# A change to a kernel

A Trainium2 kernel in raw Bass. Each change is traced through the code before it is run; then its result is given, and at the end why.

## The inputs

From the reference program:

~~~python
kernel_name = 'mk_vit_tower_cls_d1_tok_img768_r4_e47f2f'
~~~

The reference program's inputs, by name, type and shape:

~~~text
x: float32 [8, 3, 64, 64]
cls_tok: float32 [1, 1, 192]
L0_tok_W0: float32 [64, 48]
L0_tok_b0: float32 [64]
L0_tok_W1: float32 [64, 192]
L0_tok_b1: float32 [64]
L0_tok_W2: float32 [64, 768]
L0_tok_b2: float32 [64]
L0_tok_Wf: float32 [192, 192]
L0_tok_bf: float32 [192]
L0_tok_idx0: int32 [4096]
L0_tok_idx1: int32 [1024]
L0_tok_idx2: int32 [256]
L0_attn_A_real: float32 [192, 64]
L0_attn_A_imag: float32 [192, 64]
L0_attn_B_mat: float32 [192, 64]
L0_attn_C_mat: float32 [192, 64]
L0_attn_log_delta: float32 [192]
L0_ffn_w_fc: float32 [192, 6144]
L0_ffn_w_proj: float32 [6144, 192]
L0_ffn_w_gate: float32 [192, 8]
~~~

## The kernel

This version passes the check below. Parts that the changes do not touch are left out, as marked.

~~~python
import numpy as np
from contextlib import ExitStack
import concourse.bass as bass
from concourse import mybir
F32 = mybir.dt.float32
BF16 = mybir.dt.bfloat16
F16 = mybir.dt.float16
I32 = mybir.dt.int32
U32 = mybir.dt.uint32
ALU = mybir.AluOpType
ACT = mybir.ActivationFunctionType
AX = mybir.AxisListType
P = 128
B, CH, IMG = 8, 3, 64
D = 192
EMB = 64
GP = 16
# ... lines 18 to 20 left out
NS = 64
# ... lines 22 to 27 left out
assert ROW2 + 16 == P
# ... lines 29 to 31 left out
H, NE = 768, 8
HT = H // P
TILES = 2 * B + 1
ROWS = B * L
NBLK = (2 * ROWS + NE * (P - 1)) // P
XW = D + NE
WC = 1024
# ... lines 39 to 49 stand in the diff
TWO_PI = 6.2831845
LOWEST = -3.0e38
assert NBLK == 40 and NBLK % 8 == 0
HALF_ROWS = 1024
assert ROWS - HALF_ROWS < 2048
XS_RING, O_RING = 5, 6
_WIDTHS = [("ident", P), ("ltri", P), ("iota_s", P), ("iota_b", NBLK), ("off", 6), ("ids", 2 * TILES),
           ("valid", TILES), ("ew", NE), ("eidx", NE), ("sgn", B * TA), ("cmask", CG), ("regroup", P), ("row0", B), ("half0", B), ("ones", B), ("strips", B), ("row_no", 2), ("steps", TB), ("lead", 2)]
COL = {}
# ... lines 59 to 63 left out
def shape_constants():
# ... lines 65 to 68 left out
    put("ident", np.eye(P))
    put("ltri", p[:, None] < p[None, :])
    put("iota_s", p[None, :])
    put("iota_b", np.arange(NBLK)[None, :])
    low = (p < NS)[:, None]
    put("off", np.where(low, [[0.25, 0.25, 0.5, 0.25, 0.0, 0.25]], [[0.0, 0.5, 0.75, 0.25, 0.0, 0.0]]))
    rows = np.zeros((P, TILES), np.int64)
    valid = np.ones((P, TILES))
# ... lines 77 to 93 left out
    put("row0", (p == 0)[:, None] * np.ones((1, B)))
    put("half0", (p < NS)[:, None] * np.ones((1, B)))
    put("ones", np.ones((1, B)))
    put("steps", np.arange(TB)[None, :])
    put("lead", TWO_PI * np.where(low, [[0.25, 0.5]], [[0.5, 0.75]]))
# ... lines 99 to 109 left out
    for at, n in ((0, 64), (ROW2, 16)):
# ... lines 111 to 121 left out
    def inc(self, ins):
        ins.then_inc(self.s, 1)
        self.n += 1
# ... lines 125 to 129 left out
def bc(ap, axis, n):
    v = ap.unsqueeze(axis)
    shape = list(v.shape)
    shape[axis] = n
    return v.broadcast_to(shape)
def vit_layer(nc, t, out):
    with ExitStack() as ctx:
        def sb(name, shape, dt=F32):
            return ctx.enter_context(nc.sbuf_tensor(name, shape, dt))
        def sem(name):
            return ctx.enter_context(nc.semaphore(name))
        x_rows = nc.dram_tensor("x_rows", [ROWS, XW], F32, kind="Internal").ap()
        out_rows = out.rearrange("b l d -> (b l) d")
        cst = sb("cst", [P, NCONST])
        C = {n: cst[:, a:b] for n, (a, b) in COL.items()}
        ident = C["ident"]
# ... lines 146 to 177 left out
        ident16 = sb("ident16", [P, P], F16)
        ohb16 = sb("ohb16", [P, TILES + 1, NE], BF16)
        ltri16 = sb("ltri16", [P, P], BF16)
        ones16 = sb("ones16", [P, P], BF16)
# ... lines 182 to 184 left out
        blk_f = sb("blk_f", [P, 2 * TILES], F16)
        slt_f = sb("slt_f", [P, 2 * TILES], F16)
        blk_t = sb("blk_t", [P, 2 * TILES])
        blk_e = sb("blk_e", [P, NBLK])
        blk_ei = sb("blk_ei", [P, NBLK], I32)
        idx_f = sb("idx_f", [P, NBLK])
        idx = sb("idx", [P, NBLK], I32)
        blk_si = sb("blk_si", [P, NBLK], I32)
        blk_units = sb("blk_units", [P, NBLK], I32)
        late = sb("late", [P, NBLK])
        gsel = sb("gsel", [P, 2, NE])
        gate = sb("gate", [P, XS_RING])
        pick_consts = stats[:, :, :].rearrange("p k n -> p (k n)").bitcast(F16)
        ids16 = pick_consts[:, 0:2 * TILES]
        wsc_i = wsc[:, :].bitcast(I32)
        w_scale, fc_back, h_scale, out_back = wsc[:, 9:11], wsc[:, 11:12], wsc[:, 12:13], wsc[:, 13:14]
        def view(base, at, shape):
            n = int(np.prod(shape[1:]))
            v = base[0:shape[0], at:at + n]
            names = "abcd"[:len(shape) - 1]
            if len(names) > 1:
                v = v.rearrange(f"p ({' '.join(names)}) -> p {' '.join(names)}",
                                **{c: s for c, s in zip(names[1:], shape[2:])})
            return v, at + n
        u, _ = view(uroom, 0, [P, 2, B, D])
        h, _ = view(hroom, 0, [P, 2, B, D])
        byb1, at = view(hroom, B * D, [P, B, 8, 12])
        byb0, at = view(hroom, at, [P, 2, B, GP * CH])
        assert at <= 2 * B * D
        w2, _ = view(uroom, 0, [48, GP, EMB])
        wroom = sb("wroom", [P, 2 * N_FC + N_PJ])
        fc16 = wroom[:, 0:2 * N_FC].bitcast(F16)
        pj16 = wroom[:, 2 * N_FC:].bitcast(F16)
        ytab, at = view(wroom, 0, [P, 2, D, TB])
        ye, at = view(wroom, at, [P, D, TB])
        kd, at = view(wroom, at, [P, NG // 4, TA])
        kt_sb, at = view(wroom, at, [P, NG // 4, 2, 16])
        pick2, at = view(wroom, at, [P, 2, 2 * P])
        assert at <= N_FC
        fwd_k, at = view(wroom, N_FC, [P, 2, NFFT])
        t2, at = view(wroom, at, [48, 2, B, P])
        xe_ab, at = view(wroom, at, [P, 2, XP, D])
        assert at <= 2 * N_FC
        xtab, at = view(wroom, 2 * N_FC, [P, TA, D])
        xe_cd, at = view(wroom, at, [P, 2, XP, D])
        assert at <= 2 * N_FC + NE * HT * D
        xe = [xe_ab[:, 0], xe_ab[:, 1], xe_cd[:, 0], xe_cd[:, 1]]
        LAST_AT = 2 * P + 8
        SROOM = 15936
        sroom = sb("sroom", [P, SROOM])
        sm, at = view(sroom, 0, [P, 14, D])
        ssm, at = view(sroom, at, [P, 5, D])
        trig1, at = view(sroom, at, [P, 3, D])
        scr_f, at = view(sroom, at, [P, XP * D])
        px2, at = view(sroom, at, [P, 2, B * 48])
        raw1, at = view(sroom, at, [P, 8, B * 12])
        raw0, at = view(sroom, at, [P, 2, GP * B * 3])
        t1, at = view(sroom, at, [96, B, P])
        y1t, at = view(sroom, at, [EMB, B, 64])
        y2t, at = view(sroom, at, [EMB, B, P - ROW0])
        zt, at = view(sroom, at, [P, B, D])
        tok, at = view(sroom, at, [P, B, L])
        wf0, at = view(sroom, at, [EMB + 1, D])
        z_shared, at = view(sroom, at, [P, D])
        cls_row, at = view(sroom, at, [1, D])
        assert at <= SROOM, at
        yhat, at = view(sroom, 0, [P, KT, B, D])
# ... lines 252 to 260 stand in the diff
        x_last, at = view(sroom, at, [B, D])
        o_sb, _ = view(sroom, prod_at + 6144, [P, O_RING, D])
        unit_ab, at = view(sroom, at, [P, 2 * H])
        k0u, at = view(sroom, at, [B, 2, D])
        assert at <= SROOM, at
        xr_f, at = view(sroom, prod_at, [P, TILES * XW])
        xr = xr_f.rearrange("p (k w) -> p k w", w=XW)
        xr16 = xr_f.bitcast(F16).rearrange("p (k w) -> p k w", w=2 * XW)
        assert at <= prod_at + TILES * XW
        ohs_f, at = view(sroom, 0, [P, TILES * P])
        ohs = ohs_f.bitcast(F16).rearrange("p (n s k) -> p n s k", n=2, k=TILES)
        ohb_f, at = view(sroom, at, [P, TILES * NBLK])
        ohb = ohb_f.bitcast(F16).rearrange("p (n s k) -> p n s k", n=2, k=TILES)
        mvb_f, at = view(sroom, at, [P, TILES * NBLK])
        mvb = mvb_f.bitcast(F16).rearrange("p (n s k) -> p n s k", n=2, k=TILES)
        iota_f, _ = view(sroom, prod_at + 6144, [P, TILES * P // 2])
        iota16 = iota_f.bitcast(F16).rearrange("p (s k) -> p s k", k=TILES)
        picks_end = at
        gsel_e, at = view(sroom, picks_end, [P, NBLK, NE])
        ge_t, at = view(sroom, at, [P, NBLK, NE])
        xs_f, at = view(sroom, at, [P, XS_RING * XW])
        xs = xs_f.rearrange("p (k w) -> p k w", w=XW)
        xs16 = xs_f.bitcast(F16).rearrange("p (k w) -> p k w", w=2 * XW)
        assert at <= prod_at
        hs, at = view(sroom, 0, [P, 2, H])
        x3_f, at = view(sroom, at, [P, 3 * P])
        x3 = x3_f.bitcast(F16).rearrange("p (k w) -> p k w", k=2)
        hh_f, at = view(sroom, at, [P, H])
        hh = hh_f.bitcast(F16).rearrange("p (k w) -> p k w", k=2)
        hl_f, at = view(sroom, at, [P, H])
        hl = hl_f.bitcast(F16).rearrange("p (k w) -> p k w", k=2)
        assert at <= picks_end
# ... lines 293 to 295 left out
        def unit_buffer(n):
            room, kind = UNIT_ROOM[n // 3], n % 3
            if room == 0:
                return unit_ab[:, kind * H:(kind + 1) * H] if kind < 2 else stage_flat[:, 0:HT * D]
            base = uroom if room == 1 else hroom
            return base[:, kind * H:(kind + 1) * H] if kind < 2 else base[:, 2 * H:2 * H + HT * D]
        def unit_parts(n):
            e, kind = n // 3, n % 3
            if kind < 2:
                at = 2 * N_FC * kind + e * H
# ... lines 306 to 311 stand in the diff
            return 16 * (1 + (n % 3 == 1)) * sum(UNIT_ROOM[e] == UNIT_ROOM[n // 3] for e in range(n // 3 + 1))
        def x_tiles(c):
            if c == B // 2:
                return x_last[:, :], xr16[0:B, 2 * B, :]
            return (xp[:, c % 2].rearrange("p (l b) w -> p l b w", l=2),
# ... lines 317 to 320 left out
        ps = ctx.enter_context(nc.psum_tensor("ps", [P, 8, 512], F32))
        pf = ps[:, :, :].rearrange("p k n -> p (k n)")
        x3_ps = ps[:, 4, 0:3 * P // 2].bitcast(F16)
        pick2_ready, px2_in, id2_in = sem("pick2_ready"), sem("px2_in"), sem("id2_in")
        id1_in, id0_in = sem("id1_in"), sem("id0_in")
        ssm_in, const_in, tokw_in = sem("ssm_in"), sem("const_in"), sem("tokw_in")
        four_in, bound_taken = sem("four_in"), sem("bound_taken")
        trace_ready, squares_ps, squares_sb, nmr_ready = (sem("trace_ready"), sem("squares_ps"), sem("squares_sb"),
                                                          sem("nmr_ready"))
        expert_here = sem("expert_here")
# ... lines 331 to 337 stand in the diff
        byb1_ready, byb0_ready = sem("byb1_ready"), sem("byb0_ready")
        raw0_in = [sem("raw0a_in"), sem("raw0b_in")]
        vec_own = sem("vec_own")
        edge_zero = sem("edge_zero")
        abs_ready, e_ready, w_ready, ln_ready = sem("abs_ready"), sem("e_ready"), sem("w_ready"), sem("ln_ready")
# ... lines 343 to 360 left out
        y_ps, h2_ready, x_ready = sem("y_ps"), sem("h2_ready"), sem("x_ready")
# ... lines 362 to 364 left out
        strip_ps, strip_sb, lg_ready = sem("strip_ps"), sem("strip_sb"), sem("lg_ready")
# ... lines 366 to 371 left out
        base_out, x_out = sem("base_out"), sem("x_out")
        xs_clear, start_ready = sem("xs_clear"), sem("start_ready")
        landed, turn_taken = sem("landed"), sem("turn_taken")
        row_in = [sem(f"row_in{i}") for i in range(O_RING)]
        xs_in = [sem(f"xs_in{i}") for i in range(XS_RING)]
# ... lines 377 to 382 left out
        ROOTS = ["half"] + [("first", c) for c in range(B // 2)] + ["last"] + [("both", c) for c in range(B // 2)] + ["last"]
# ... lines 384 to 387 left out
        def root_tiles(a, n):
            if ROOTS[n] == "half":
# ... lines 390 to 392 left out
            part, c = ROOTS[n]
            if part == "first":
# ... lines 395 to 397 left out
        marks = {}
        @block.sync
        def _(sp):
            sp.dma_start(id1[:, :], t["id1"]).then_inc(id1_in, 16)
            sp.dma_start(id0[:, :], t["id0"]).then_inc(id0_in, 16)
            for n, name in enumerate(("a_real", "a_imag", "b_mat", "c_mat")):
                for half in range(2):
                    sp.dma_start(ssm[NS * half:NS * half + NS, n, :], t[name]).then_inc(rates_in if n < 2 else ssm_in, 16)
# ... lines 406 to 421 left out
            for rows in (slice(0, ROW0), slice(ROW2, P)):
# ... lines 423 to 435 left out
            def unit_loads_of(e, kinds=range(3)):
                at = e * H
                for n in [3 * e + kind for kind in kinds]:
                    before = [m for m in range(e) if UNIT_ROOM[m] == UNIT_ROOM[e]]
                    if before:
                        sp.wait_ge(piece_low, 3 * before[-1] + n % 3 + 1)
                    if n % 3 == 0:
                        sp.dma_start(unit_buffer(n), t["w_fc"][0:P, at:at + H]).then_inc(unit_in(n), 16)
                    elif n % 3 == 1:
                        for k in range(2):
                            sp.dma_start(unit_buffer(n)[D2 * k:D2 * k + D2], t["w_fc"][P:D, at:at + H]).then_inc(unit_in(n), 16)
                    else:
                        sp.dma_start(unit_buffer(n), t["w_proj"][:, e * HT * D:(e + 1) * HT * D]).then_inc(unit_in(n), 16)
            sp.wait_ge(bound_taken, 2 * BOUND_PIECES)
            sp.wait_ge(h_sb, 9)
            unit_loads_of(0)
            unit_loads_of(1)
            sp.wait_ge(uhat_ps, B)
            unit_loads_of(2)
            sp.wait_ge(h2_ready, B)
            sp.wait_ge(h2last_ready, 1)
# ... lines 457 to 473 stand in the diff
                sp.wait_ge(row_in[i % O_RING], 16 * (i // O_RING + 1))
                sp.sem_inc(landed, 1)
        @block.gpsimd
        def _(pool):
            nc.gpsimd.memset(y2t[:, :, :], 0.0).then_inc(edge_zero, 1)
# ... lines 479 to 486 left out
            for half in range(2):
                for g in range(GP):
                    nc.gpsimd.indirect_dma_start(
                        raw0[:, half, g * B * 3:(g + 1) * B * 3], None, t["px0"], bass.IndirectOffsetOnAxis(
                            ap=id0[:, half * GP + g:half * GP + g + 1].bitcast(U32), axis=0)).then_inc(raw0_in[half], 16)
# ... lines 492 to 509 left out
            def gather(i):
                r = i % XS_RING
                nc.gpsimd.indirect_dma_start(xs[:, r, :], None, x_rows, bass.IndirectOffsetOnAxis(
                    ap=idx[:, i:i + 1].bitcast(U32), axis=0), bounds_check=ROWS - 1,
                    oob_is_err=False).then_inc(xs_in[r], 16)
            def scatter(i):
                pool.wait_ge(landed, pool.value_load(blk_si[0:1, i:i + 1], min_val=1, max_val=NBLK + 1))
# ... lines 517 to 522 left out
            pool.wait_ge(xs_clear, 1)
            pool.wait_ge(x_out, 48)
            for i in range(XS_RING):
                gather(i)
            pool.wait_ge(start_ready, 1)
            for i in range(NBLK):
                scatter(i)
                if i + XS_RING < NBLK:
                    pool.wait_ge(gate_seen, 2 * i + 2)
                    gather(i + XS_RING)
            pool.wait_ge(landed, NBLK + 1)
        @block.scalar
        def _(act):
# ... lines 536 to 540 left out
            nc.scalar.activation(sm[:, 1], sm[:, 0], ACT.Exp, scale=-1.0).then_inc(e_ready, 1)
# ... lines 542 to 545 left out
            nc.scalar.activation(sm[:, 12], rate, ACT.Exp, scale=float(NT)).then_inc(env1_ready, 1)
            for b in range(TB):
                ins = nc.scalar.activation(ye[:, :, b], rate, ACT.Exp, scale=float(b))
            ins.then_inc(yenv_ready, 1)
            def xenvelopes():
                for a in range(TA):
                    ins = nc.scalar.activation(xtab[:, a], rate, ACT.Exp, scale=float(TB * a))
                    if a % XP == XP - 1:
                        ins.then_inc(xenv_ready, 1)
            def xsines(k):
                act.wait_ge(xfrac_ready, k + 1)
                nc.scalar.activation(xe[k], xe[k], ACT.Sin, scale=TWO_PI).then_inc(xsin_ready, 1)
            def xturns(k):
                for a in range(XP):
                    ins = nc.scalar.activation(xe[k][:, a], turn, ACT.Identity, scale=float(TB * (k * XP + a)),
                                               bias=C["off"][:, 0:1])
                ins.then_inc(xturn_ready, 1)
            def level1_patches():
                act.wait_ge(raw1_in, 16 * 8)
                nc.scalar.activation(byb1, raw1.rearrange("p g (b c) -> p b g c", b=B),
                                     ACT.Copy).then_inc(byb1_ready, 1)
            def level2():
# ... lines 568 to 573 left out
                nc.scalar.activation(t1.rearrange("p b s -> p (b s)"), pf[0:96, 2048:3072], ACT.Copy).then_inc(t1_sb, 1)
# ... lines 575 to 578 left out
            def level12_fused():
                act.wait_ge(z_ps, 1)
                nc.scalar.activation(zt[0:ROW0].rearrange("p (g b) d -> p g (b d)", b=2), ps[0:ROW0, 0:4, 0:2 * D],
                                     ACT.Copy).then_inc(z_sb, 1)
            def by_image(half):
                act.wait_ge(raw0_in[half], 16 * GP)
                nc.scalar.activation(byb0[:, half].rearrange("p b (g c) -> p b g c", g=GP),
                                     raw0[:, half].rearrange("p (g b c) -> p b g c", g=GP, b=B),
                                     ACT.Copy).then_inc(byb0_ready, 1)
            def turned(half, b0, b1):
                act.wait_ge(t0_ps, 1 + half + b0 // 2)
                at = 256 * b0 if half else 2048
                nc.scalar.activation(tok[ROW0:ROW2, b0:b1, 1 + P * half:1 + P * half + P],
                                     pf[ROW0:ROW2, at:at + (b1 - b0) * P].rearrange("p (b s) -> p b s", b=b1 - b0),
                                     ACT.Copy).then_inc(t0_sb, 1)
            def last_column():
                act.wait_ge(t0_sb, 1 + B // 2)
                nc.scalar.activation(last_col[ROW0:ROW2, :, :].rearrange("p b c -> p (b c)")[:, 0:B * B:B + 1],
                                     tok[ROW0:ROW2, :, NT], ACT.Copy).then_inc(last_ready, 1)
            def khat_inputs():
                act.wait_ge(kt_ps, 1)
                nc.scalar.activation(kt_sb.rearrange("p g b c -> p (g b c)"), ps[:, 6, 0:2 * D],
                                     ACT.Copy).then_inc(kt_ready, 1)
            def khat_copies():
                act.wait_ge(khat_ps, 1)
                nc.scalar.activation(khat[:, :, :].rearrange("p (x y) d -> p x (y d)", x=2), ps[:, 4:6, 0:2 * D], ACT.Copy)
                nc.scalar.activation(k0[:, :, :].rearrange("p k d -> p (k d)"), ps[0:B, 6, 0:2 * D],
                                     ACT.Copy).then_inc(khat_ready, 1)
            def fused(half):
                for c in range(4):
                    act.wait_ge(h_ps, 4 * half + c + 1)
                    ins = nc.scalar.activation(h[:, half, 2 * c:2 * c + 2, :].rearrange("p b d -> p (b d)"),
                                               ps[:, c, 0:2 * D], ACT.Copy)
                    ins.then_inc(h_sb if half else h_copied, 1)
                if half == 0:
                    act.wait_ge(h_copied, B // 2)
                    nc.scalar.activation(h[0:1, 0], bc(cls_row[:, :], 1, B), ACT.Copy).then_inc(h_sb, 4)
# ... lines 616 to 620 left out
            nc.scalar.activation(t2.rearrange("p q b s -> p (q b s)"), pf[0:48, 0:2048], ACT.Copy).then_inc(t2_sb, 1)
# ... lines 622 to 625 left out
            nc.scalar.activation(trig1[:, :], trig1[:, :], ACT.Sin, scale=TWO_PI).then_inc(sin1_ready, 1)
            for k in range(2):
                act.wait_ge(yfrac_ready, k + 1)
                nc.scalar.activation(ytab[:, k], ytab[:, k], ACT.Sin, scale=-TWO_PI, bias=C["lead"][:, k:k + 1]).then_inc(ysin_ready, 1)
# ... lines 630 to 646 left out
            def high_parts(*units):
                for n in units:
                    act.wait_ge(unit_in(n), unit_loads(n))
                    high, _, scale = unit_parts(n)
                    nc.scalar.activation(high, unit_buffer(n), ACT.Copy, scale=scale).then_inc(piece_high, 1)
            def first_norm(c):
                act.wait_ge(nmr_ready, c)
                for lt in range(2):
                    for b in (2 * c, 2 * c + 1):
                        j = 8 * lt + b
                        ins = nc.scalar.activation(u[:, lt, b], h[:, lt, b], ACT.Identity, scale=rstd[:, j:j + 1],
                                                   bias=nmr[:, j:j + 1])
                ins.then_inc(u_ready, 1)
            def second_norm(c):
# ... lines 661 to 663 left out
                for lt in range(2):
                    for m in range(2):
                        j = 8 * lt + 2 * c + m
                        nc.scalar.activation(xp[:, c % 2, 2 * lt + m, :], h[:, lt, 2 * c + m], ACT.Identity,
                                             scale=rstd[:, j:j + 1], bias=nmr[:, j:j + 1]).then_inc(x_ready, 1)
                x_high(c)
            def x_high(k):
                if k < B // 2:
                    act.wait_ge(x_ready, 4 * k + 4)
# ... lines 673 to 675 left out
                nc.scalar.activation(parts[..., 0:D], whole, ACT.Copy).then_inc(xhigh_ready, 1)
            def x_turned(c):
                act.wait_ge(xt_ps, c + 1)
                nc.scalar.activation(xt[:, 0, :], ps[:, x_bank(c), :], ACT.Copy)
                nc.scalar.activation(xt[0:D2, 1, :], ps[0:D2, x_bank(c) + 1, :], ACT.Copy).then_inc(xt_sb, 1)
            def strips(c):
                act.wait_ge(strip_ps, c + 1)
                nc.scalar.activation(lgt, ps[:, x_bank(c), 0:P], ACT.Copy).then_inc(strip_sb, 1)
            first_norm(1)
            act.wait_ge(u00_ps, 1)
            nc.scalar.activation(k0u[:, 1], ps[0:B, 5, 0:D], ACT.Copy).then_inc(u00_ready, 1)
            first_norm(2)
            act.wait_ge(h_ps, B + 1)
            nc.scalar.activation(h_last[:, :], ps[0:B, 7, LAST_AT:LAST_AT + D], ACT.Copy).then_inc(h_sb, 1)
            first_norm(3)
            act.wait_ge(scale_ready, 1)
            high_parts(0, 1, 2)
# ... lines 693 to 696 left out
            high_parts(3, 4, 5)
# ... lines 698 to 701 left out
            nc.scalar.activation(last_parts, ps[:, 2, 0:D], ACT.Copy).then_inc(parts_sb, 1)
            x_turned(2)
            second_norm(3)
            strips(2)
            x_turned(3)
            act.wait_ge(xt_ps, B // 2 + 1)
            nc.scalar.activation(xt_last[:, 0], ps[:, 2, 0:B], ACT.Copy)
# ... lines 709 to 720 stand in the diff
                                     ACT.Gelu_apprx_tanh, scale=fc_back).then_inc(hs_ready, 1)
                high_parts(*units_beside(i)[0:1])
                act.wait_ge(ht_ps, i + 1)
                nc.scalar.activation(hh[:, par].rearrange("p (k n) -> p k n", k=2), ps[:, 2:4, 0:H // 2], ACT.Copy, scale=h_scale).then_inc(hh_ready, 1)
                high_parts(*units_beside(i)[1:2])
            for i in range(NBLK):
                gelu(i, i % 2)
        @block.vector
        def _(dve):
            own = Chain(dve, vec_own)
# ... lines 731 to 762 left out
            def whole_turns(bank, n, m):
                return pf[:, 512 * bank:512 * bank + n * m].rearrange("p (a b) -> p a b", b=m)
            def turns(dst, steps, offset):
                return own.inc(v.tensor_scalar(dst, turn, float(steps), C["off"][:, offset:offset + 1], ALU.mult, ALU.add))
# ... lines 767 to 769 left out
            own.inc(v.tensor_scalar(pick2[:, 0], scr_f[:, 0:2 * P], C["row_no"][:, 0:1], None, ALU.is_equal))
            v.tensor_scalar(pick2[:, 1], scr_f[:, 0:2 * P], C["row_no"][:, 1:2], None, ALU.is_equal).then_inc(pick2_ready, 1)
# ... lines 772 to 777 left out
            own.link(v.tensor_tensor(y_turns, bc(turn, 2, TB), bc(C["steps"], 1, D), ALU.mult))
            for k in range(2):
                whole = whole_turns(4, D, TB)
                own.link(v.tensor_scalar(whole, y_turns, C["off"][:, 1 + k:2 + k], MAGIC, ALU.add, ALU.add))
# ... lines 782 to 784 left out
            def part(k):
# ... lines 786 to 794 left out
            for k in range(TA // XP):
                part(k)
# ... lines 797 to 811 left out
            for k in range(2):
                own.inc(v.tensor_tensor(ytab[:, k], ytab[:, k], bc(sm[:, 3 + k], 2, TB), ALU.mult))
# ... lines 814 to 820 left out
            def root(what):
                n = roots[0]
                assert ROOTS[n] == what
# ... lines 824 to 833 left out
            v.tensor_tensor(zt[ROW0:P].rearrange("p (g b) d -> p g b d", b=2),
                            ps[ROW0:P, 0:4, 0:2 * D].rearrange("p g (b d) -> p g b d", b=2),
                            bc(bc(z_shared[ROW0:P, :], 1, 2), 1, 4), ALU.add).then_inc(z_sb, 1)
# ... lines 837 to 849 left out
            for c in range(1, CG - 1):
                own.link(v.scalar_tensor_tensor(out=kd, in0=k_all[:, :, :, c], scalar=C["cmask"][:, c:c + 1], in1=kd,
                                                op0=ALU.mult, op1=ALU.add))
            v.scalar_tensor_tensor(out=kd, in0=k_all[:, :, :, CG - 1], scalar=C["cmask"][:, CG - 1:CG], in1=kd,
                                   op0=ALU.mult, op1=ALU.add).then_inc(ksb_ready, 1)
            def first_stats(c):
# ... lines 856 to 862 left out
                return root(("first", c))
# ... lines 864 to 869 left out
            def first_norm(c, n):
                dve.wait_ge(rstd_ready, n + 1)
                for half in range(2):
                    for b in (2 * c, 2 * c + 1):
                        ins = norm(8 * half + b, P, h[:, half, b], u[:, half, b])
# ... lines 875 to 885 left out
            def low_parts(*units):
                for n in units:
                    dve.wait_ge(piece_high, n + 1)
                    high, low, scale = unit_parts(n)
                    v.scalar_tensor_tensor(out=low, in0=unit_buffer(n), scalar=scale, in1=high, op0=ALU.mult,
                                           op1=ALU.subtract).then_inc(piece_low, 1)
            def traces():
                dve.wait_ge(bound_taken, 2 * BOUND_PIECES)
                diag = rt[:, :, :, :].rearrange("p a k e -> p (a k e)")[:, 0:2 * P].rearrange("p (w n) -> p w n", w=2)
                own.link(v.tensor_tensor(diag, ps[:, 7, 0:2 * P].rearrange("p (w n) -> p w n", w=2), bc(ident, 1, 2), ALU.mult))
                v.tensor_reduce(squares[:, :], diag, AX.X, ALU.add).then_inc(trace_ready, 1)
                own.inc(v.tensor_copy(ident16[:, :], ident))
                own.inc(v.tensor_copy(ltri16[:, :], C["ltri"]))
                own.inc(v.memset(ones16[:, :], 1.0))
                own.inc(v.memset(ohb16[:, TILES], 0.0))
            def scales():
# ... lines 902 to 914 left out
                v.tensor_scalar(wsc_i[:, 9:14], wsc_i[:, 2:7], 23, None, ALU.arith_shift_left).then_inc(scale_ready, 1)
            def products(c, f):
# ... lines 917 to 919 left out
                kr, ki = (bc(khat[:, 2 * k + f], 1, 2) for k in range(2))
# ... lines 921 to 944 left out
            def pair_logits(c):
                dve.wait_ge(logit_ps, c + 1)
                v.tensor_copy(lg[:, 0:2 * B].rearrange("p (l b) e -> p l b e", l=2)[:, :, 2 * c:2 * c + 2, :],
                              ps[:, x_bank(c) + 1, 0:P].rearrange("p (l b e) -> p l b e", l=2, b=2)[..., 0:NE]).then_inc(lg_ready, 1)
# ... lines 949 to 962 left out
            mean_times_root(1, n1, nmr_ready)
            traces()
            dve.wait_ge(khat_ready, 1)
            products(0, 0)
            mean_times_root(2, n2, nmr_ready)
# ... lines 968 to 973 stand in the diff
            first_norm_last()
            low_parts(0, 1, 2)
            n0 = second_stats(0)
            products(2, 0)
            mean_times_root(0, n0, norm_ready)
# ... lines 979 to 983 left out
            n2 = second_stats(2)
            pair_logits(0)
            mean_times_root(2, n2, norm_ready)
            n3 = second_stats(3)
            pair_logits(1)
# ... lines 989 to 997 stand in the diff
            own.inc(v.tensor_copy(lg[0:B, 2 * B], ps[0:B, 2, P:P + NE]))
            pair_logits(3)
            dve.wait_ge(lg_ready, B // 2)
            own.sync()
            ew = bc(C["ew"], 1, TILES)
            def pick(src, top, oh):
                own.link(v.tensor_reduce(top, src, AX.X, ALU.max))
                own.link(v.tensor_tensor(rt[:, 0], src, bc(top, 2, NE), ALU.is_equal))
                own.link(v.tensor_tensor(rt[:, 0], rt[:, 0], ew, ALU.mult))
                own.link(v.tensor_reduce(rs[:, 3], rt[:, 0], AX.X, ALU.max))
                own.link(v.tensor_tensor(oh, ew, bc(rs[:, 3], 2, NE), ALU.is_equal))
# ... lines 1009 to 1014 left out
            v.tensor_tensor(ohb16[:, 0:TILES], rt[:, 0], bc(C["valid"], 2, NE), ALU.mult).then_inc(oh_ready, 1)
# ... lines 1016 to 1020 left out
            own.inc(v.tensor_tensor(rt[:, 1], oh1[:, :, :], bc(rs[:, 7], 2, NE), ALU.mult))
            own.link(v.tensor_tensor(rt[:, 2], oh2[:, :, :], bc(rs[:, 8], 2, NE), ALU.mult))
            v.tensor_tensor(xr[:, :, D:XW], rt[:, 1], rt[:, 2], ALU.add).then_inc(gates_ready, 1)
# ... lines 1024 to 1031 left out
            own.link(v.scalar_tensor_tensor(out=rt[:, 0], in0=bc(cnt[:, 3], 1, TILES), scalar=float(P), in1=rank[:, 0:TILES],
# ... lines 1033 to 1043 left out
            marks["blocks"] = own.n
            dve.wait_ge(iota_ready, 1)
            blk_k, slt_k, ids_k = (a.rearrange("p (n k) -> p n k", n=2) for a in (blk_f[:, :], slt_f[:, :], ids16))
            own.link(v.tensor_tensor(ohb, bc(iota16[:, 0:NBLK], 1, 2), bc(blk_k, 2, NBLK), ALU.is_equal))
            own.inc(v.tensor_tensor(mvb, ohb, bc(ids_k, 2, NBLK), ALU.mult))
            for n in range(2):
                v.tensor_tensor(ohs[:, n], iota16, bc(slt_k[:, n], 1, P), ALU.is_equal).then_inc(pick_ready, 1)
            own.link(v.tensor_tensor(ge_t, bc(C["iota_b"], 2, NE), bc(cnt[:, 2], 1, NBLK), ALU.is_ge))
# ... lines 1052 to 1057 left out
            signed = ps[:, 0, 0:NBLK]
# ... lines 1059 to 1063 left out
            own.inc(v.tensor_tensor(gsel_e, bc(C["eidx"], 1, NBLK), bc(blk_e[:, :], 2, NE), ALU.is_equal))
            own.link(v.tensor_tensor(ge_t, ge_t, bc(cnt[:, 2], 1, NBLK), ALU.mult))
# ... lines 1066 to 1070 left out
            def gates(i):
                r = i % XS_RING
                v.tensor_tensor(gsel[:, i % 2], xs[:, r, D:XW], gsel_e[:, i, :], ALU.mult).then_inc(gate_seen, 1)
                dve.wait_ge(gate_seen, 2 * i + 1)
                v.tensor_reduce(gate[:, r:r + 1], gsel[:, i % 2], AX.X, ALU.add).then_inc(gate_seen, 1)
            def output(i):
# ... lines 1077 to 1080 left out
                v.tensor_scalar(o_sb[:, i % O_RING], ps[:, 5 + i % 2, 0:D], gate[:, i % XS_RING:i % XS_RING + 1], None,
                                ALU.mult).then_inc(o_ready, 1)
            def hidden(i):
                par = i % 2
                dve.wait_ge(hh_ready, i + 1)
# ... lines 1086 to 1098 stand in the diff
                    turned(i + 1, (i + 1) % 2)
                    gates(i + 1)
                low_parts(*units_beside(i - 1)[1:2])
                output(i - 1)
                low_parts(*units_beside(i)[0:1])
                hidden(i)
            output(NBLK - 1)
# ... lines 1106 to 1114 stand in the diff
            for q in range(2):
                for b in range(B):
                    at = (q * B + b) * P
                    for k in range(2):
                        ins = mm(pf[0:48, at:at + P], lhsT=px2[:, k, b * 48:(b + 1) * 48], rhs=pick2[:, k].rearrange("p (s q) -> p q s", q=2)[:, q],
                                 start=k == 0, stop=k == 1)
            ins.then_inc(t2_ps, 1)
            def bounds(n):
# ... lines 1123 to 1125 left out
                for k in range(WC // P):
                    part = room[:, k * P:(k + 1) * P]
                    ins = mm(ps[:, 7, w * P:(w + 1) * P], lhsT=part, rhs=part, start=n % BOUND_PIECES == 0 and k == 0,
# ... lines 1129 to 1134 left out
            for g in range(GP):
                q, gg = g // 8, g % 8
                ins = mm(ps[0:EMB, 3, 0:B * 16], lhsT=w2[:, g, :],
# ... lines 1138 to 1141 left out
            for b in range(B):
                k = 2048 + b * P
                ins = nc.tensor.transpose(pf[0:96, k:k + P], byb1[:, b].rearrange("p g c -> p (g c)"), ident)
# ... lines 1145 to 1148 left out
            for k in range(2):
                ins = mm(ps[0:EMB, 6, :], lhsT=w1[:, k, :], rhs=t1[:, :, k * 64:(k + 1) * 64], start=k == 0, stop=k == 1)
# ... lines 1151 to 1153 left out
            def turn_level0(half):
                pe.wait_ge(byb0_ready, half + 1)
                for b in range(B):
                    k = 512 * (b // 2) + P * (b % 2) if half else 2048 + P * b
                    ins = mm(pf[ROW0:ROW2, k:k + P], lhsT=byb0[:, half, b], rhs=ident, start=True, stop=True)
                    if half and b % 2:
                        ins.then_inc(t0_ps, 1)
                if not half:
                    ins.then_inc(t0_ps, 1)
            def fused(half):
                for c in range(4):
                    if half:
                        pe.wait_ge(t0_sb, 2 + c)
                    for m in range(2):
                        at = P * half
                        ins = mm(ps[:, c, m * D:(m + 1) * D], lhsT=tok[:, 2 * c + m, at:at + P],
# ... lines 1170 to 1174 left out
            mm(ps[ROW0:P, 6, 0:D], lhsT=w0[:, :], rhs=wf0[:, :], start=True, stop=True).then_inc(zs_ps, 1)
            for b in range(B):
                mm(ps[0:ROW0, b // 2, (b % 2) * D:(b % 2) * D + D], lhsT=y1t[:, b, :], rhs=wf[:, 0, :],
                   start=True, stop=True)
                ins = mm(ps[ROW0:P, b // 2, (b % 2) * D:(b % 2) * D + D], lhsT=y2t[:, b, :], rhs=wf[:, 1, :],
# ... lines 1180 to 1193 left out
            for g in range(NG):
                rows, at = TA * (g % 4), 2048 + (g // 4) * P
                ins = mm(pf[rows:rows + TA, at:at + P],
# ... lines 1197 to 1204 left out
            for g in range(NG // 4):
                for b in range(4):
                    ins = mm(ps[TA * b:TA * b + TA, 6, TA * g:TA * g + TA], lhsT=kd[:, g, :],
                             rhs=C["regroup"][:, TA * b:TA * b + TA], start=True, stop=True)
# ... lines 1209 to 1212 left out
            for kt in range(KT):
                dst = ps[:, 4 + kt // 2, (kt % 2) * D:(kt % 2) * D + D]
                for b in range(2):
                    mm(dst, lhsT=fwd_k[:, b, kt * P:(kt + 1) * P], rhs=kt_sb[:, :, b], start=b == 0, stop=b == 1)
            mm(ps[0:B, 6, 0:D], lhsT=C["half0"], rhs=ytab[:, 0, :, 0], start=True, stop=True)
            mm(ps[0:B, 6, D:2 * D], lhsT=C["ones"], rhs=sm[:, 13], start=True, stop=True).then_inc(khat_ps, 1)
            def transform(c):
                pe.wait_ge(u_ready, c + 1)
                for f in range(2):
# ... lines 1222 to 1225 left out
                    for k in range(2):
                        kt = 2 * k + f
                        for m in range(2):
                            ins = mm(ps[:, 2 * f + k, 0:2 * D], lhsT=fwd[:, m, kt * P:(kt + 1) * P],
# ... lines 1230 to 1234 left out
            mm(ps[:, 7, 2 * P:2 * P + 2], lhsT=C["ones"][:, 0:1].broadcast_to([P, P]), rhs=squares[:, :], start=True,
               stop=True).then_inc(squares_ps, 1)
            pe.wait_ge(khat_ready, 1)
            mm(ps[0:B, 5, 0:D], lhsT=C["row0"], rhs=u[:, 0, 0, :], start=True, stop=True).then_inc(u00_ps, 1)
            def turn_x(c):
                pe.wait_ge(x_ready, 4 * c + 4)
                if c == 1:
                    pe.wait_ge(h2_ready, 6)
                elif c:
                    pe.wait_ge(lg_ready, c - 1)
                for m in range(4):
                    nc.tensor.transpose(ps[:, x_bank(c), m * P:(m + 1) * P], xp[:, c % 2, m, 0:P], ident)
                    ins = nc.tensor.transpose(ps[0:D2, x_bank(c) + 1, m * P:(m + 1) * P], xp[:, c % 2, m, P:D], ident)
                ins.then_inc(xt_ps, 1)
            def logit_strips(c):
                pe.wait_ge(xt_sb, c + 1)
                for k, (w, rows) in enumerate(((wga, P), (wgb, D2))):
                    for m in range(4):
                        ins = mm(ps[TA * m:TA * m + TA, x_bank(c), 0:P], lhsT=w[:, :], rhs=xt[0:rows, k, m * P:(m + 1) * P],
                                 start=k == 0, stop=k == 1)
                ins.then_inc(strip_ps, 1)
            def logits_back(c):
                pe.wait_ge(strip_sb, c + 1)
                nc.tensor.transpose(ps[:, x_bank(c) + 1, 0:P], lgt, ident).then_inc(logit_ps, 1)
            def inverse(c, *halves):
# ... lines 1260 to 1262 left out
                for lt in halves:
                    for kt in range(KT):
                        ins = mm(ps[:, y_bank(c) + lt, 0:2 * D], lhsT=inv[:, kt, lt * P:(lt + 1) * P],
                                 rhs=yhat[:, kt, 2 * c:2 * c + 2, :], start=kt == 0, stop=kt == KT - 1)
                    ins.then_inc(y_ps, 1)
            def last_positions():
                sgn = C["sgn"].rearrange("p (b c) -> p b c", b=B)
                for c in range(B // 2):
                    for m in range(2):
                        for f in range(2):
                            at = TA * (2 * m + f)
                            ins = mm(ps[at:at + TA, 2, 0:D], lhsT=sgn[:, 2 * c + m, :], rhs=yhat[:, 2 + f, 2 * c + m, :],
# ... lines 1275 to 1279 left out
            for b in range(B):
                ins = mm(ps[0:B, 7, LAST_AT:LAST_AT + D], lhsT=last_col[:, b, :], rhs=zt[:, b, :], start=b == 0, stop=b == B - 1)
# ... lines 1282 to 1299 left out
            mm(ps[0:B, 3, 0:D], lhsT=C["strips"], rhs=last_parts, start=True, stop=True).then_inc(ylast_ps, 1)
            logit_strips(2)
            pe.wait_ge(h2_ready, B)
            beside(18)
            turn_x(3)
            pe.wait_ge(xlast_ready, 1)
            nc.tensor.transpose(ps[:, 2, 0:B], x_last[:, 0:P], ident[0:B, 0:B])
            nc.tensor.transpose(ps[0:D2, 3, 0:B], x_last[:, P:D], ident[0:B, 0:B]).then_inc(xt_ps, 1)
            logits_back(2)
            beside(10)
            logit_strips(3)
            pe.wait_ge(xt_sb, B // 2 + 1)
# ... lines 1312 to 1317 stand in the diff
            for j in range(TILES):
                n = TILES - j
# ... lines 1320 to 1334 stand in the diff
                for k in range(3):
                    ins = nc.tensor.transpose(x3_ps[:, k * P:(k + 1) * P], xs16[:, r, k * P:(k + 1) * P], ident16[:, :])
                ins.then_inc(bt_ps, 1)
# ... lines 1338 to 1348 stand in the diff
                    pe.wait_ge(o_ready, i - 1)
                for k in range(HT):
                    mm(ps[:, 5 + par, 0:D], lhsT=hh[:, par, k * P:(k + 1) * P],
                       rhs=pj16[:, bass.ds(e * HT * D + (N_PJ + k * D), D)], start=k == 0, stop=False)
                pe.wait_ge(hl_ready, i + 1)
                for k in range(HT):
                    for hidden in (hh, hl):
                        ins = mm(ps[:, 5 + par, 0:D], lhsT=hidden[:, par, k * P:(k + 1) * P],
# ... lines 1357 to 1359 left out
            def turn_hidden(i, par):
                pe.wait_ge(hs_ready, i + 1)
                for k in range(HT):
                    ins = nc.tensor.transpose(ps[:, 2 + k // 3, (k % 3) * P:(k % 3 + 1) * P],
                                              hs[:, par, k * P:(k + 1) * P], ident)
                ins.then_inc(ht_ps, 1)
            def expert(i):
                return pe.value_load(blk_ei[0:1, i:i + 1], min_val=0, max_val=NE - 1)
            pe.wait_ge(expert_ready, 1)
            pe.wait_ge(idx_ready, 1)
            def units_of_expert(i):
                if i < NE:
                    pe.wait_ge(piece_low, pe.value_load(blk_units[0:1, i:i + 1], min_val=3, max_val=UNITS))
                    pe.sem_inc(expert_here, 1)
                elif i == NE:
                    pe.wait_ge(piece_low, UNITS)
# ... lines 1376 to 1393 stand in the diff
    from concourse.bass_utils import run_bass_kernel_spmd
    a = {k: np.asarray(v) for k, v in inputs.items()}
    x = a["x"]
    def patches(p):
        n = IMG // p
# ... lines 1399 to 1427 left out
~~~

## The check

Each version is built for the chip and then run in the instruction-level simulator with its race detector on. The run must end, and the outputs must be finite and agree with the reference within bounds. A version can fail by a data race, a semaphore race, a deadlock, NaN or inf, wrong values, a read of memory that it has not written, or a refusal by the build. The simulator fills memory that was never written with NaN and refuses most reads of bytes that still belong to an earlier tile.

## Change 1, to the kernel above

~~~diff
--- before.py
+++ after.py
@@ -39,11 +39,12 @@
 N_FC, N_PJ = NE * H, NE * HT * D
 BOUND_PIECES = D * N_FC // P // WC
 UNITS = 3 * NE
-UNIT_ROOM = [0, 0, 1, 0, 2, 1, 0, 2]
-READY_UNITS = 11
+UNIT_ROOM = [0, 0, 1, 2, 0, 1, 2, 0]
+ARRAY_LOWS = range(3, 9)
+READY_UNITS = 15
+BESIDE = [(15, 16), (17,), (18, 19), (20,), (21, 22), (23,)]
 def units_beside(i):
-    first = READY_UNITS + 2 * i
-    return [n for n in (first, first + 1) if n < UNITS]
+    return BESIDE[i] if i < len(BESIDE) else ()
 assert D * N_FC // P == N_PJ == BOUND_PIECES * WC
 EPS = 1e-5
 MAGIC = 1.5 * 2.0 ** 23
@@ -252,9 +253,12 @@
         prod_at = at
         at += TILES * XW
         xt, at = view(sroom, at, [P, 2, 4 * P])
+        scaled_ident, _ = view(sroom, prod_at + 6144 - 5 * P // 2, [P, 2, P])
+        minus16_f, _ = view(sroom, prod_at + 6144 - P // 2, [P, P // 2])
+        minus16 = minus16_f.bitcast(F16)
         xt_last, at = view(sroom, at, [P, 2, B])
         lgt, at = view(sroom, at, [P, P])
-        assert at <= prod_at + 6144
+        assert at <= prod_at + 6144 - 5 * P // 2
         cross, _ = view(wroom, D * TB, [P, 2, 2, 2, D])
         at = prod_at + 6144
         xp, at = view(sroom, at, [P, 2, 4, D])
@@ -306,6 +310,9 @@
                 return fc16[:, at:at + H], fc16[:, at + N_FC:at + N_FC + H], w_scale[:, 0:1]
             at = e * HT * D
             return pj16[:, at:at + HT * D], pj16[:, at + N_PJ:at + N_PJ + HT * D], w_scale[:, 1:2]
+        def low_banks(n):
+            at = 1 + 3 * (n % 2)
+            return ps[:, at:at + (2 if n % 3 < 2 else 3), 0:2 * D]
         def unit_in(n):
             return units_in[3 * UNIT_ROOM[n // 3] + n % 3]
         def unit_loads(n):
@@ -331,7 +338,7 @@
         rates_in, logd_in, fk_in = sem("rates_in"), sem("logd_in"), sem("fk_in")
         bound_in = [sem(f"bound_in{i}") for i in range(4)]
         units_in = [sem(f"units_in{i}") for i in range(9)]
-        scale_ready = sem("scale_ready")
+        scale_ready, turns_ready, low_ps = sem("scale_ready"), sem("turns_ready"), sem("low_ps")
         piece_high, piece_low = sem("piece_high"), sem("piece_low")
         xhigh_ready, xlow_ready = sem("xhigh_ready"), sem("xlow_ready")
         raw1_in = sem("raw1_in")
@@ -457,17 +464,19 @@
             for lt in range(2):
                 sp.dma_start(out[:, P * lt:P * lt + P, :].rearrange("b l d -> l b d"), h[:, lt]).then_inc(base_out, 16)
             sp.dma_start(out[:, NT, :], h_last[:, :]).then_inc(base_out, 16)
-            unit_loads_of(3, (0, 1))
+            sp.wait_ge(base_out, 48)
+            sp.wait_ge(x_ready, 2 * B)
+            unit_loads_of(3)
             rows = x_rows.rearrange("(b l) w -> l b w", b=B)
             sp.wait_ge(gates_ready, 1)
             sp.wait_ge(xlow_ready, B // 2 + 1)
             for lt in range(2):
                 sp.dma_start(rows[P * lt:P * lt + P], xr[:, B * lt:B * lt + B, :]).then_inc(x_out, 16)
             sp.dma_start(rows[NT], xr[0:B, 2 * B, :]).then_inc(x_out, 16)
-            unit_loads_of(3, (2,))
-            sp.wait_ge(base_out, 48)
             sp.sem_inc(landed, 1)
-            for e in range(4, NE):
+            unit_loads_of(4)
+            sp.wait_ge(xs_in[1], 16)
+            for e in range(5, NE):
                 unit_loads_of(e)
             sp.wait_ge(x_out, 48)
             for i in range(NBLK):
@@ -709,12 +718,28 @@
             nc.scalar.activation(xt_last[0:D2, 1], ps[0:D2, 3, 0:B], ACT.Copy).then_inc(xt_sb, 1)
             x_high(B // 2)
             strips(3)
+            def array_low(*units):
+                for n in units:
+                    act.wait_ge(low_ps, n - ARRAY_LOWS[0] + 1)
+                    _, low, _ = unit_parts(n)
+                    banks = low_banks(n)
+                    nc.scalar.activation(low.rearrange("p (k n) -> p k n", n=2 * D), banks, ACT.Copy).then_inc(piece_low, 1)
             act.wait_ge(xlow_ready, B // 2)
             nc.scalar.activation(iota16, bc(C["iota_s"], 2, TILES), ACT.Copy).then_inc(iota_ready, 1)
-            high_parts(*range(6, 9))
+            act.wait_ge(piece_low, ARRAY_LOWS[0])
+            array_low(3)
+            high_parts(6)
+            array_low(4)
             act.wait_ge(gap_ready, 1)
             nc.scalar.activation(rs[:, 5], rs[:, 4], ACT.Exp).then_inc(gexp_ready, 1)
-            high_parts(9, 10)
+            high_parts(7, 8)
+            array_low(5)
+            nc.scalar.activation(xs, bc(bc(C["ones"][:, 0], 1, XS_RING), 2, XW), ACT.Copy, scale=0.0).then_inc(xs_clear, 1)
+            high_parts(9, 10, 11)
+            array_low(6, 7)
+            high_parts(12, 13)
+            array_low(8)
+            high_parts(14)
             def gelu(i, par):
                 act.wait_ge(fc_ps, i + 1)
                 nc.scalar.activation(hs[:, par].rearrange("p (k n) -> p k n", k=2), ps[:, 0:2, 0:H // 2],
@@ -968,6 +993,10 @@
             n3 = first_stats(3)
             products(0, 1)
             scales()
+            dve.wait_ge(scale_ready, 1)
+            for w in range(2):
+                own.inc(v.tensor_scalar(scaled_ident[:, w], ident, w_scale[:, w:w + 1], None, ALU.mult))
+            v.tensor_scalar(minus16, ident, -1.0, None, ALU.mult).then_inc(turns_ready, 1)
             mean_times_root(3, n3, nmr_ready)
             products(1, 0)
             products(1, 1)
@@ -989,9 +1018,7 @@
             mean_times_root(3, n3, norm_ready)
             last_positions()
             pair_logits(2)
-            low_parts(3, 4)
             own.inc(v.memset(lg[:, 2 * B], 0.0))
-            v.memset(xs, 0.0).then_inc(xs_clear, 1)
             own.inc(v.tensor_copy(ids16, C["ids"]))
             own.sync()
             dve.wait_ge(last_logit_ps, 1)
@@ -1086,13 +1113,15 @@
                 v.scalar_tensor_tensor(out=hl[:, par].rearrange("p (k n) -> p k n", k=2), in0=ps[:, 2:4, 0:H // 2],
                                        scalar=h_scale, in1=hh[:, par].rearrange("p (k n) -> p k n", k=2),
                                        op0=ALU.mult, op1=ALU.subtract).then_inc(hl_ready, 1)
-            low_parts(5, 6, 7)
             turned(0, 0)
             gates(0)
-            low_parts(8, 9, 10)
+            dve.wait_ge(piece_low, ARRAY_LOWS[-1] + 1)
+            low_parts(9, 10)
             turned(1, 1)
             gates(1)
+            low_parts(11, 12)
             hidden(0)
+            low_parts(13, 14)
             low_parts(*units_beside(0)[0:1])
             for i in range(1, NBLK):
                 if i + 1 < NBLK:
@@ -1106,9 +1135,9 @@
         @block.tensor
         def _(pe):
             mm = nc.tensor.matmul
-            def beside(n):
+            def beside(n, bank=1):
                 for _ in range(n):
-                    mm(ps[:, 1, 0:P], lhsT=ones16[:, :], rhs=ltri16[:, :], start=True, stop=True)
+                    mm(ps[:, bank, 0:P], lhsT=ones16[:, :], rhs=ltri16[:, :], start=True, stop=True)
             pe.wait_ge(const_in, 16)
             pe.wait_ge(px2_in, 16)
             pe.wait_ge(pick2_ready, 1)
@@ -1312,6 +1341,22 @@
             mm(ps[0:B, 2, P:P + NE], lhsT=xt_last[:, 0], rhs=wga[:, 0:NE], start=True, stop=False)
             mm(ps[0:B, 2, P:P + NE], lhsT=xt_last[0:D2, 1], rhs=wgb[:, 0:NE], start=False, stop=True).then_inc(last_logit_ps, 1)
             logits_back(3)
+            def array_low(*units):
+                for n in units:
+                    pe.wait_ge(piece_high, n + 1)
+                    if n < ARRAY_LOWS[0] + 2:
+                        pe.wait_ge(lg_ready, B // 2)
+                    else:
+                        pe.wait_ge(piece_low, n - 1)
+                    high, _, _ = unit_parts(n)
+                    banks = low_banks(n)
+                    for k in range(2 if n % 3 < 2 else 3):
+                        part = slice(2 * D * k, 2 * D * k + 2 * D)
+                        mm(banks[:, k], lhsT=scaled_ident[:, n % 3 // 2], rhs=unit_buffer(n)[:, part], start=True, stop=False)
+                        ins = mm(banks[:, k], lhsT=minus16, rhs=high[:, part], start=False, stop=True)
+                    ins.then_inc(low_ps, 1)
+            pe.wait_ge(turns_ready, 1)
+            array_low(3, 4)
             pe.wait_ge(oh_ready, 1)
             mm(ps[:, 7, 0:(TILES + 1) * NE], lhsT=ltri16[:, :], rhs=ohb16[:, :, :].rearrange("p k e -> p (k e)"),
                start=True, stop=False)
@@ -1320,15 +1365,15 @@
                 ins = mm(ps[:, 7, (j + 1) * NE:(TILES + 1) * NE], lhsT=ones16[:, :], rhs=bc(ohb16[:, j], 1, n),
                          start=False, stop=j == TILES - 1)
             ins.then_inc(rank_ps, 1)
-            pe.wait_ge(vec_own, marks["blocks"])
-            beside(20)
+            array_low(5, 6)
             for k in range(2 * TILES):
                 if k % TILES == 0:
                     pe.wait_ge(pick_ready, k // TILES + 1)
                 ins = mm(ps[:, 0, 0:NBLK], lhsT=ohs[:, k // TILES, :, k % TILES], rhs=mvb[:, k // TILES, :, k % TILES],
                          start=k == 0, stop=k == 2 * TILES - 1)
             ins.then_inc(slot_ps, 1)
-            beside(50)
+            array_low(7, 8)
+            beside(20, 7)
             def turn_rows(i):
                 r = i % XS_RING
                 pe.wait_ge(xs_in[r], 16 * (i // XS_RING + 1))
@@ -1338,11 +1383,15 @@
             def up(i, e, par):
                 pe.wait_ge(bt_sb, i + 1)
                 for half in range(2):
+                    if half and i + 1 < NBLK:
+                        units_of_expert(i + 1)
+                        e_next = expert(i + 1)
                     for n, (x, w) in enumerate(((0, 0), (2, 0), (0, 1), (1, 2), (1, 3))):
                         ins = mm(ps[:, half, 0:H // 2], lhsT=x3[:, par, x * P:(x + 1) * P],
                                  rhs=fc16[:, bass.ds(e * H + (w * N_FC + half * (H // 2)), H // 2)],
                                  start=n == 0, stop=n == 4)
                 ins.then_inc(fc_ps, 1)
+                return e_next if i + 1 < NBLK else None
             def down(i, e, par, first):
                 pe.wait_ge(hh_ready, i + 1)
                 if not first:
@@ -1376,18 +1425,16 @@
             units_of_expert(0)
             e_before = expert(0)
             turn_rows(0)
-            up(0, e_before, 0)
+            e = up(0, e_before, 0)
             turn_rows(1)
             turn_hidden(0, 0)
             for i in range(1, NBLK):
-                units_of_expert(i)
-                e = expert(i)
-                up(i, e, i % 2)
+                e_next = up(i, e, i % 2)
                 if i + 1 < NBLK:
                     turn_rows(i + 1)
                 down(i - 1, e_before, (i - 1) % 2, i <= 2)
                 turn_hidden(i, i % 2)
-                e_before = e
+                e_before, e = e, e_next
             down(NBLK - 1, e_before, 1, False)
 def kernel(**inputs):
     import concourse.bacc as bacc
~~~

### Trace

1. The diff, hunk by hunk.
- `UNIT_ROOM` is permuted. `ARRAY_LOWS = range(3, 9)`, `READY_UNITS = 15` and the `BESIDE` table are new.
- `scaled_ident` and `minus16` are new views of `sroom`.
- `low_banks(n)` gives PSUM banks 1.. or 4...
- Semaphores `turns_ready` and `low_ps` are new.
- SP: expert 3 loads move behind `base_out` 48 and `x_ready` 16. `landed` increments earlier, and experts 5 to 7 load behind `xs_in[1]`.
- ACT: `array_low` copies PSUM to the low pieces, and the `xs` clear moves here.
- DVE: builds the scaled identities, drops `low_parts(3..8)` and `memset(xs)`, and reorders the rest.
- PE: `beside` gets a bank, `array_low` is added, the `marks["blocks"]` wait goes, and `up` waits for the next block's expert.

2. Space for the identities. `yhat` is 4·8·192 = 6144 columns, so `prod_at` = 6144. `xr` takes 3400, `xt` 1024, `xt_last` 16 and `lgt` 128, which ends at offset 4568. The new limit is 6144 − 320 = 5824. `scaled_ident` lies at 11968..12224 and `minus16` at 12224..12288, just under `xp`. The first-phase `tok` may cover these bytes. Its readers are the token-stage matmuls and `last_column`, which precede the transforms that DVE's products follow. No conflict appears.

3. Are the rooms free? Expert 3 now uses `hroom`: 2·768 + 1152 = 2688 of 3072 columns. The last readers of `h` are the output DMAs (`base_out` 48) and `second_norm` (`x_ready` 2B), and both are waited for. Expert 4 waits for `piece_low` 4, 5, 6, expert 5 for 7, 8, 9, expert 6 for 10, 11, 12, and expert 7 for 13, 14, 15. Each is the previous owner's low piece in that room.

4. Is `piece_low` mixed between engines? DVE makes 1..3, then ACT has `act.wait_ge(piece_low, ARRAY_LOWS[0])` and makes 4..9. DVE then has `dve.wait_ge(piece_low, ARRAY_LOWS[-1] + 1)` and makes 10 onward. The hand-overs are ordered.

5. Arithmetic of `array_low`. 2·384 = 768 = H and 3·384 = 1152 = HT·D, so each output fits one bank. `n % 3 // 2` gives scale 0, 0, 1. An fp32 pass of w·scale and an f16 pass of −high accumulate in one group with `start=True` then `stop=True`. ACT reads PSUM and writes f16 to SBUF, which is legal. All 128 partitions of each buffer are loaded, kind 1 by two half loads.

6. Does `xs` get zeros? `C["ones"][:, 0]` is broadcast to [P, 5, 200] with `scale=0.0`. It is written before the gathers, which wait for `xs_clear`. `xs` sits at 4176..5176 inside the old `yhat`. ACT has by then waited for `low_ps`, which PE posts after its inverse and last-position matmuls. Ordered.

7. Deadlock by `up`'s new wait? Without `up(0)` finishing, DVE can reach unit 10, because `turned(1, 1)` needs `turn_rows(1)`. That gives 11 units, and block 1 at expert 1 needs 6. In `up(1)` DVE reaches 16 units and block 2 at expert 2 needs 9. In `up(2)` 18 against 12, `up(3)` 19 against 15, `up(4)` 21 against 18, `up(5)` 22 against 21, and `up(6)` 24 against 24. ACT's highs keep pace: unit 23 follows gelu(5). For the experts, roughly 514 rows each are expected. SP, PE and ACT chains before the loop: unit 5 needs `piece_low` 4, unit 6 needs 5, unit 7 needs 6 and unit 8 needs 7. Every one is supplied by an earlier ACT copy, and none waits backwards.

8. Register rotation. `e_before, e = e, e_next` hands each expert to its own `up` and `down`. The last `up` returns None, which goes unused.

9. Bank reuse between low units. Unit 3 uses banks 4,5; 4 uses 1,2; 5 uses 4,5,6; 6 uses 1,2; 7 uses 4,5; 8 uses 1,2,3. Units 3 and 4 wait for `lg_ready` 4, behind the last logit copies. Later ones wait for `piece_low >= n - 1`, which is the drain of unit n−2. Within the sequence this holds.

10. `beside(20, 7)` follows `pick_ready` 2, which DVE gives after the printed uses of rank. Some bank 7 readers are left out. The removed `vec_own` wait preceded only `beside(20)` and matmuls that still wait for `pick_ready`.

11. Who protects banks after units 7 and 8? ACT drains unit 7 (banks 4,5) in `array_low(6, 7)`, posting `piece_low` 8. It drains unit 8 (banks 1,2,3) in `array_low(8)`, posting 9, only after `high_parts(12, 13)`, which wait for expert 4's DMA loads. PE after unit 8's matmuls runs `beside(20, 7)`, `expert_ready`, `idx_ready`, then `units_of_expert(0)`. Its threshold is `value_load(blk_units[0:1, i:i + 1], min_val=3, ...)`, which is 3 for expert 0. Then `turn_rows(0)` waits only for `xs_in[0]` and transposes into `x3_ps = ps[:, 4, ...]`. PE's highest wait so far is `piece_low` 7, for unit 8. Unit 7's read of bank 4 needs 8.

12. Does another chain close it? `xs_in[0]` comes from a gather behind `xs_clear`, and ACT posts that right after `array_low(5)`, before 6 to 8. `x_out` comes from SP, behind `gates_ready`. The index signals belong to the block computation, whose printed lines touch no low unit. None reaches `piece_low` 8.

13. Bank 1 is looser still. `up(0)` waits for `bt_sb` 1 from `turned(0, 0)`, and DVE's wait for 9 stands after `gates(0)`. Half 1 then calls `units_of_expert(1)`. With about 514 rows on expert 0 the value is again 3. The matmul into `ps[:, 1, 0:384]` with `start` on is then unordered with ACT's copy of unit 8 from bank 1. `turn_hidden` (banks 2,3) waits for `hs_ready`, behind ACT's copies, so it is safe. The Trainium skill's PSUM page says a PE write and a ScalarE read of the same bank and quadrant at once is a collision and that hardware does not arbitrate.

14. Weighing. Layout, arithmetic, counters and liveness hold. The fault is the missing drain wait between low units 7 and 8 and the first expert block: bank 4 in `turn_rows(0)`, then bank 1 in `up(0)`. Computation of `blk_units` is left out, and only a floor of 9 in it would close this, which `min_val=3` speaks against. The forecast is a PSUM data race reported by the detector.

Verdict before the run: it fails with a data race (chance of passing: 14 in 100).

### Result

The version failed with a data race.

~~~text
PsumBankConflict: PSUM bank conflict (core 0): PE WRITE(ps) and the earlier Activation READ(ps) both use PSUM bank 4, partitions 0-31, and nothing orders them: the earlier instruction is Activation instruction #183 and engine PE is only synchronized with Activation instructions through #182.
Prior Instruction I-1450 : ACT Activation wait:S[low_ps]>=5 out=[dt.float16@wroom_set+19968:[[43008, 128], [1, 768]]] in=[dt.float32@ps_set+2048:[[4096, 128], [512, 2], [1, 384]], 0, 1, 0] func=ActivationFunctionType.Copy  update:S[piece_low]++1
Current Instruction I-3401 :  PE Matmult wait:S[xs_in0]>=16 out=[dt.float16@ps_set+4096:[[8192, 128], [1, 128]]] in=[dt.float16@ident16_set:[[128, 128], [1, 128]], dt.float16@sroom_set+8352:[[31872, 128], [1, 128]]] start_tensor_calc=True stop_tensor_calc=True is_transpose=True tile_size=(128, 128) tile_position=(0, 0) 
~~~

## Trying a fix

Steps 11 and 13 found this fault. Activation #183 waits for `low_ps` 5, so it drains unit 7 from banks 4 and 5. The PE write is `turn_rows(0)`. PE needs `piece_low` 8 there and 9 before `up(0)` reuses bank 1; one wait for 9 supplies both.

~~~diff
--- before.py
+++ after.py
@@ -1423,4 +1423,5 @@
                 elif i == NE:
                     pe.wait_ge(piece_low, UNITS)
+            pe.wait_ge(piece_low, ARRAY_LOWS[-1] + 1)
             units_of_expert(0)
             e_before = expert(0)
~~~

A count of 9 includes both ACT drains, so banks 1 to 5 are free before the expert blocks. No cycle appears: `array_low(8)` needs PE's earlier `low_ps` 6 and expert 4's loads, which need only `piece_low` 6. DVE's increments from 10 onward follow its own wait for 9, so the count raises no semaphore race. The remaining risk is a second fault, hidden so far, in left-out lines or in the new wait inside `up`. Chance of passing: 85 in 100.

The patched version passed the check.

The patched version passed, though it was not run on a chip. The patch cures the reported bank 4 conflict. The bank 1 hazard was never reported alone. `turn_rows(0)` needs 8, so waiting for 9 gives up its overlap with unit 8's drain. A wait for 8 there and for 9 before `up(0)` would keep it. The forecast's "need only `piece_low` 6" is false: SP queues expert 4's loads behind `sp.wait_ge(gates_ready, 1)` too.

## Why change 1 failed

The deciding rule, from the Trainium skill's PSUM page, is that two engines' accesses to one bank and quadrant must be ordered. Before the change the low pieces were made by DVE from SBUF, so ACT had no low-piece reads of PSUM for these writes to meet.

On a chip, by that page, hardware does not arbitrate. If the accesses overlap, it raises `PSUM_COLLISION` and the colliding reads mostly return wrong data.

The trace in hindsight. The forecast of a data race was right, and steps 11 and 13 hold. In `array_low` PE's last wait covers unit 6's drain, so both of the last two drains were left open.

Step 7's "roughly 514 rows each" and step 13's value of 3 for the second block are guesses about the data, and the computation of `blk_units` is left out. The failing run settles that no unseen line orders bank 4. It says nothing of bank 1, step 13's second hazard. The patched version waits for 9 before both `turn_rows(0)` and `up(0)`, so it is free of both hazards whatever `blk_units` holds.

To carry over. When PSUM banks are reused in a rotating sequence where each step waits for the drain two steps back, check that the last two drains are waited for before the next phase writes those banks.
